# A change to a kernel

A Trainium2 kernel in raw Bass. Each change is traced through the code before it is run; then its result is given, and at the end why.

## The inputs

The reference program's inputs, by name, type and shape:

~~~text
L0_attn_x: float32 [4, 1024, 512]
L0_attn_wq: float32 [512, 512]
L0_attn_wk: float32 [512, 512]
L0_attn_wv: float32 [512, 512]
L0_attn_wo: float32 [512, 512]
L0_attn_bo: float32 [512]
L0_ffn_W1: float32 [2048, 512]
L0_ffn_b1: float32 [2048]
L0_ffn_W2: float32 [512, 2048]
L0_ffn_b2: float32 [512]
L1_attn_Wq: float32 [512, 512]
L1_attn_bq: float32 [512]
L1_attn_Wk: float32 [512, 512]
L1_attn_bk: float32 [512]
L1_attn_Wv: float32 [512, 512]
L1_attn_bv: float32 [512]
L1_attn_Wo: float32 [512, 512]
L1_attn_bo: float32 [512]
L1_ffn_W0: float32 [2048, 512]
L1_ffn_bias0: float32 [2048]
L1_ffn_W1: float32 [512, 2048]
L1_ffn_bias1: float32 [512]
~~~

## The kernel

This version passes the check below. Parts that the changes do not touch are left out, as marked.

~~~python
from contextlib import ExitStack
from dataclasses import dataclass
from dataclasses import dataclass
import numpy as np
import concourse.bass as bass
from concourse import mybir
F32 = mybir.dt.float32
F32R = mybir.dt.float32r
F16 = mybir.dt.float16
BF16 = mybir.dt.bfloat16
ALU = mybir.AluOpType
ACT = mybir.ActivationFunctionType
AX = mybir.AxisListType
P = 128
BATCH, SEQ, D, HID = 4, 1024, 512, 2048
# ... lines 16 to 18 left out
HT = HID // P
CH = 512
NCH = BATCH * SEQ // CH
CT = CH // P
# ... lines 23 to 27 left out
QMAX = 7.0
LIN_EPS = 1e-6
TERN = 0.05
ROUND = 12582912.0
FLOOR = -3.0e38
LINE = 2048
class Program(ExitStack):
# ... lines 35 to 42 left out
    def semaphore(self, name, start=0, by=None):
# ... lines 44 to 51 left out
class Phase(ExitStack):
# ... lines 53 to 55 left out
    def semaphore(self, name, start=0):
# ... lines 57 to 69 left out
def bank_counts(name, size, before=0):
    return [(f"{name}_filled{k}", 1 + len(range(k, before, size))) for k in range(size)] + [(f"{name}_freed{k}", 1) for k in range(size)]
def f32(ap):
    return ap.bitcast(F32)
# ... lines 74 to 138 left out
def phase_qkv0(nc, program, psum, ident, x_t, wq, wk, wv, q_dram, k_dram, v_dram, ffn_w, first, qk_stored, v_stored):
# ... lines 140 to 145 left out
    with Phase(program) as ctx:
        sb = lambda n, s, d: ctx.enter_context(nc.sbuf_tensor(n, s, d))
        sem = ctx.semaphore
# ... lines 149 to 200 left out
        with nc.Block() as block:
# ... lines 202 to 406 left out
            def _(dve):
# ... lines 408 to 449 left out
                def body(b, last):
# ... lines 451 to 455 left out
                    for c in range(2):
                        for j in range(2 * GROUPS):
# ... lines 458 to 461 left out
                            dve.tensor_tensor(qk_out[:, j % 4, 1, :], psum[:, 2 + j % 6, :], f32(qk_out[:, j % 4, 0, :]),
                                              ALU.subtract).then_inc(qk_lo, 1)
# ... lines 464 to 500 left out
def phase_attention(nc, program, psum, ident, q_dram, k_dram, v_dram, o_dram, ffn_w, first, qkv_stored, tern, kept, tmp, after, ahead):
# ... lines 502 to 524 left out
    with Phase(program, ahead) as ctx:
        sb = lambda n, s, d: ctx.enter_context(nc.sbuf_tensor(n, s, d))
        sem = ctx.semaphore
# ... lines 528 to 576 left out
        SHORT = [(1, 0, t, g) for t in range(CT) for g in range(HPG)]
        LONG = [(1, 1, t, g) for t in range(CT) for g in range(HPG)]
        BEHIND = 5
        ROUND = SHORT[:BEHIND] + [(0, 1, None, None)] + SHORT[BEHIND:] + LONG[:BEHIND] + [(1, 0, None, None)] + LONG[BEHIND:]
# ... lines 581 to 585 left out
        def ring():
# ... lines 587 to 595 left out
            for u in range(NU):
                at += -at % N_BANKS if u % 2 == 0 else 0
                k = head = 0
                for _, order in STEPS:
                    for what in order:
# ... lines 601 to 604 left out
                        elif what == "e":
                            take(("e", u, k), n_banks(ROUND[k]))
# ... lines 607 to 636 left out
        with nc.Block() as block:
            @block.gpsimd
            def _(pool):
# ... lines 640 to 647 left out
                def ternarize(i, n, last):
# ... lines 649 to 651 left out
                    pool.sem_inc(passed, 1)
# ... lines 653 to 655 left out
                    pool.sem_inc(passed, 1)
                    pool.tensor_tensor(out, tiles(above[n], n), tiles(below[n], n), ALU.subtract).then_inc(tern_step, 1)
                    pool.wait_ge(tern_step, before + 3)
                    pool.sem_inc(passed, 1)
                    pool.tensor_tensor(tiles(below[n], n), tiles(w, n), f32(out), ALU.mult).then_inc(tern_step, 1)
                    pool.wait_ge(tern_step, before + 4)
                    if not last:
                        pool.sem_inc(passed, 1)
                        load_raw(i + 1, n)
                def fold_kept(i, n, fold):
# ... lines 666 to 668 left out
                    pool.sem_inc(passed, 1)
                    pool.tensor_tensor(dst, below[n][:, 0:half], below[n][:, half:2 * half], ALU.add).then_inc(tern_step, 1)
# ... lines 671 to 674 left out
                def body(i, last):
                    for s in range(2):
                        for n in range(N_STEPS):
# ... lines 678 to 682 left out
                            for g in range(HPG):
                                for at, (c, j, q0, col) in enumerate(diagonal(n)):
                                    blk = probs[:, n % 2, g, col:col + P]
                                    if at == 0:
                                        pool.wait_ge(p_ready, 2 + 2 * ST_PER_UNIT * i + ST_PER_UNIT * s + HPG * n + g + 1)
                                        pool.sem_inc(passed, 1)
# ... lines 689 to 747 left out
            def _(pe):
# ... lines 749 to 814 left out
                def entry(u, s, k, end):
                    if not end:
                        e = ROUND[k]
# ... lines 818 to 835 left out
                pe.sem_inc(ones_done, 2)
# ... lines 837 to 855 left out
            def _(act):
                act.sem_inc(p_ready, 2)
                act.sem_inc(o_read, 1)
# ... lines 859 to 886 left out
            def _(dve):
                def maximum(at, banks, e, u):
# ... lines 889 to 904 left out
                    if not isinstance(at, int):
                        dve.sem_inc(passed, 1)
# ... lines 907 to 914 left out
                def normalize(u, c, part):
# ... lines 916 to 927 left out
                    else:
# ... lines 929 to 931 left out
                        dve.tensor_tensor(o_out[:, c, :], o_raw[:, :], recip[:, :], ALU.mult).then_inc(o_normed, 1)
                def entries(u, s, first, to):
                    for k in range(first, to):
                        at = PER_ROUND * u + k
                        maximum(at, banks_of(s, "e", k), ROUND[k], u)
# ... lines 937 to 941 left out
                def split_projection():
# ... lines 943 to 945 left out
                    for stage, loaded, hi, lo in ((w_stage, w_loaded, after.w_hi, after.w_lo), (o_stage, oo_loaded, after.o_hi, after.o_lo)):
                        dve.wait_ge(loaded, 32)
                        for k in range(2):
                            part = slice(2 * k, 2 * k + 2)
# ... lines 950 to 952 left out
                            dve.tensor_tensor(flat(lo[:, part, :]), stage[k], f32(flat(hi[:, part, :])), ALU.subtract).then_inc(lo_done, 1)
                    low = slice(HD, HD + 1)
                    dve.wait_ge(bias_loaded, 32)
                    dve.tensor_copy(after.bias, bias_stage).then_inc(hi_done, 1)
                    dve.wait_ge(hi_done, 5)
                    dve.tensor_tensor(after.bias[low, :], bias_stage[low, :], f32(after.bias[low, :]), ALU.subtract).then_inc(lo_done, 1)
# ... lines 959 to 980 left out
                for k in range(GROUPS):
                    dve.wait_ge(next_hi, k + 1)
                    dve.tensor_tensor(after.next_lo[:, k, :], after.o_in[:, k, :], f32(after.next_hi[:, k, :]), ALU.subtract).then_inc(next_lo, 1)
class Banks:
    def __init__(self, nc, ctx, name, psum, first, size, per_iter, before=0):
# ... lines 986 to 1007 left out
class LayerNorm:
    FROM = 2 * CT
    def __init__(self, nc, ctx, name):
        sem = lambda k: ctx.semaphore(f"{name}_{k}")
# ... lines 1012 to 1016 left out
        self.summed, self.got_stats, self.got_mean = sem("summed"), sem("got_stats"), sem("got_mean")
# ... lines 1018 to 1022 left out
    def pool_part(self, pool, n):
        pool.wait_ge(self.got_mean, n * CT + CT)
        pool.sem_inc(self.passed, 1)
        pool.tensor_scalar(self.vareps[:, :], self.meanvar[:, :, 1], LN_EPS, None, ALU.add).then_inc(self.eps_added, 1)
# ... lines 1027 to 1035 left out
    def statistics_of(self, dve, n, t, src):
        dve.wait_ge(self.summed, self.FROM + n * CT + t + 1)
        dve.bn_stats(self.stats[:, t, :], src(t)).then_inc(self.got_stats, 1)
    def aggregate(self, dve, n):
        dve.wait_ge(self.got_stats, n * CT + CT)
        dve.sem_inc(self.passed, 1)
        for t in range(CT):
            dve.bn_aggr(self.meanvar[:, t, :], self.stats[:, t, :]).then_inc(self.got_mean, 1)
    def normalize_tiles(self, dve, n, src, dst):
        dve.wait_ge(self.got_rstd, n + 1)
        for t in range(CT):
            dve.tensor_scalar(dst(t), src(t), self.meanvar[:, t, 0:1], self.rstd[:, t:t + 1],
                              ALU.subtract, ALU.mult).then_inc(self.normed, 1)
def rows(vec):
    return vec.rearrange("(o n) -> o n", o=1).to_broadcast([P, vec.shape[0]])
def phase_out0(nc, program, psum, ident, x, o_dram, x1_dram, tern, kept, alpha, got, ffn0_b1, b1c, ahead):
    NT = tern.shape[2]
    PIECES = 4
    with Phase(program, ahead) as ctx:
        sb = lambda n, s, d: ctx.enter_context(nc.sbuf_tensor(n, s, d))
        sem = ctx.semaphore
# ... lines 1057 to 1059 left out
        x1 = sb("p3_x1", [P, 2, CT, D], F32)
# ... lines 1061 to 1083 left out
        with nc.Block() as block:
            @block.sync
            def _(sp):
# ... lines 1087 to 1091 left out
                def body(b, last):
                    for c in range(2):
                        if not last:
                            sp.wait_ge(ln.summed, ln.FROM + 8 * b + 4 * c + 4)
                            sp.dma_start(xs[:, c, :, :], x_v[b + 1, c]).then_inc(x_loaded[c], 16)
                        elif c == 0:
                            sp.wait_ge(o_lo_done, 2 * BATCH)
                            sp.wait_ge(stored[0], 1 + 16 * b)
                            sp.dma_start(got.x1, x1_dram[0].rearrange("(t p) d -> p t d", p=P)).then_inc(next_loaded, 16)
                        sp.wait_ge(ln.normed, 8 * b + 4 * c + 4)
                        sp.dma_start(x1_dram[2 * b + c].rearrange("(t p) d -> p t d", p=P), x1[:, c, :, :]).then_inc(stored[c], 16)
# ... lines 1103 to 1141 left out
            def _(pe):
                for t in range(CT):
                    banks.fill(got.tile(pe, banks.bank(CT + t), o_hi[1], o_lo[1], t), CT + t)
                def body(b, last):
                    for c in range(2):
                        pe.wait_ge(o_lo_done, 2 * b + c + 3)
                        for t in range(CT):
                            m = CT * c + t
                            pe.wait_ge(ln.summed, ln.FROM + 8 * b + m + 1)
# ... lines 1151 to 1153 left out
                for k in range(KT):
                    pe.wait_ge(ln.summed, ln.FROM + 8 * (BATCH - 1) + k + 1)
                    for t in range(CT):
                        mm = pe.transpose(psum[:, k, t * P:(t + 1) * P], got.x1[:, t, k * P:(k + 1) * P], ident[:, :])
                    mm.then_inc(turned, 1)
                pe.wait_ge(ln.summed, ln.FROM + 8 * BATCH)
# ... lines 1160 to 1171 left out
            def _(dve):
                def o_split(b, c):
                    dve.wait_ge(o_hi_done, 2 * b + c + 1)
                    dve.tensor_tensor(o_lo[c], o_in[c], f32(o_hi[c]), ALU.subtract).then_inc(o_lo_done, 1)
                dve.sem_inc(ln.summed, ln.FROM)
                dve.tensor_reduce(totals[:, 0:2], kept[:, :, :, :].rearrange("p n i k -> p n (i k)"), AX.X, ALU.add).then_inc(reduced, 1)
                def body(b, last):
                    for c in range(2):
                        dve.wait_ge(x_loaded[c], 16 * b + 16)
                        dve.wait_ge(stored[c], 1 + 16 * b)
                        tile = lambda t: x1[:, c, t, :]
                        for t in range(CT):
                            m = CT * c + t
                            banks.wait_full(dve, b, m)
                            dve.tensor_tensor(x1[:, c, t, :], banks.bank(m), xs[:, c, t, :], ALU.add).then_inc(ln.summed, 1)
# ... lines 1187 to 1197 left out
                def next_x():
                    dve.wait_ge(counted, 2 * PIECES)
                    dve.tensor_reduce(totals[:, 2:4], counts[:, :, :], AX.X, ALU.add).then_inc(reduced, 1)
                    for k in range(KT):
                        dve.wait_ge(xt_hi, k + 1)
                        dve.tensor_tensor(got.xT_lo[:, k, :], psum[:, k, :], f32(got.xT_hi[:, k, :]), ALU.subtract).then_inc(xt_lo, 1)
# ... lines 1204 to 1209 left out
                dve.tensor_tensor(alpha[:, :], psum[:, 0, 0:2], per_count[:, 2:4], ALU.mult).then_inc(alpha_step, 1)
def phase_ffn0(nc, program, psum, ident, tern, kept, alpha, b1c, b2, got, x1_dram, y_dram, y_stored, after, ahead):
    with Phase(program, ahead) as ctx:
        sb = lambda n, s, d: ctx.enter_context(nc.sbuf_tensor(n, s, d))
        sem = ctx.semaphore
# ... lines 1215 to 1218 left out
        BL = 32
        pieces, turned = got.x1.rearrange("p t d -> p (t d)"), after.x1
        h = sb("p4_h", [P, 2, CH], F32)
        h_hi = sb("p4_h_hi", [P, 2, CH], F32R)
        h_lo = sb("p4_h_lo", [P, 2, CH], F32R)
        ys = after.ys[:, 1, :].rearrange("p (t d) -> p t d", t=CT)
# ... lines 1225 to 1228 left out
        H = Banks(nc, ctx, "p4_hbank", psum, 4, 2, 2 * HT, before=1)
        max_bank = psum[:, 6, 0:P]
        passed = sem("p4_passed")
        next_loaded = sem("p4_next_loaded")
        bias_loaded, x_loaded, cleared = sem("p4_bias_loaded"), sem("p4_x_loaded"), sem("p4_cleared")
        x_turned = sem("p4_x_turned")
        xt_hi, xt_lo = sem("p4_xt_hi", KT), sem("p4_xt_lo", 2 + KT)
        hh_done, hl_done = sem("p4_h_hi_done"), sem("p4_h_lo_done", 2)
        h_used = sem("p4_h_used", 1)
        y_done, y_maxed, run_max = sem("p4_y_done"), sem("p4_y_maxed"), sem("p4_run_max")
        w_loaded = [sem(f"p4_w_loaded{c}") for c in range(2)]
        w_hi_done, w_lo_done = sem("p4_w_hi_done"), sem("p4_w_lo_done", 2)
        max_turned, quant_step = sem("p4_max_turned"), sem("p4_quant_step")
        w_half = lambda ap, b, c: ap[:, bass.ds(b, 1), 2 * c:2 * c + 2, :].rearrange("p o k n -> p (o k n)")
        ctx.clear_former()
        with nc.Block() as block:
            @block.sync
            def _(sp):
# ... lines 1247 to 1249 left out
                def load_x(chunk):
                    for q in range(P // BL):
                        for k in range(KT):
                            to = pieces[q * BL:(q + 1) * BL, k * CH:(k + 1) * CH].rearrange("j (m i) -> j m i", i=BL)
                            cols = slice(k * P + q * BL, k * P + (q + 1) * BL)
                            sp.dma_start(to, x1_dram[chunk].rearrange("(m j) d -> j m d", j=BL)[:, :, cols]).then_inc(x_loaded, 16)
                load_x(1)
                def body(b, last):
# ... lines 1258 to 1263 left out
                    if last:
                        sp.wait_ge(y_stored, 1 + 32 * b)
                        sp.dma_start(after.ys[:, 0, :].rearrange("p (t d) -> p t d", t=CT),
                                     y_dram[0].rearrange("(t p) d -> p t d", p=P)).then_inc(next_loaded, 16)
                        sp.wait_ge(xt_lo, 2 + 2 * KT * BATCH)
                        sp.dma_start(after.x1[:, :].rearrange("p (t d) -> p t d", t=CT),
                                     x1_dram[0].rearrange("(t p) d -> p t d", p=P)).then_inc(next_loaded, 16)
                    for c in range(2):
                        if not last:
                            sp.wait_ge(x_turned, KT * (2 * b + c + 1))
                            load_x(2 * b + c + 2)
                        sp.wait_ge(y_maxed, 8 * b + 4 * c + 4)
                        sp.dma_start(y_dram[2 * b + c].rearrange("(t p) d -> p t d", p=P), ys[:, :, :]).then_inc(y_stored, 16)
                batches(sp, body)
                sp.wait_ge(next_loaded, 32)
# ... lines 1279 to 1285 stand in the diff
            @block.scalar
            def _(act):
                def x_hi(b, c, k):
                    act.wait_ge(x_turned, 8 * b + KT * c - KT + k + 1)
                    act.activation(xT_hi[c][:, k, :], turned[:, k * CH:(k + 1) * CH], ACT.Copy).then_inc(xt_hi, 1)
                def body(b, last):
                    for c in range(2):
                        for t in range(HT):
                            m = HT * c + t
                            H.wait_full(act, b, m)
                            act.wait_ge(hl_done, 2 * HT * b + m + 1)
                            H.free(act.activation(h[:, t % 2, :], H.bank(m), ACT.Gelu, bias=b1c[:, t:t + 1], scale=alpha[:, 0:1]), m)
                            if t == 1:
                                Y.wait_filled(act, CT - 1, 2 * b + c)
                            else:
                                act.wait_ge(h_used, 1 + (HT - 1) * (2 * b + c) + max(0, t - 1))
                            act.sem_inc(passed, 1)
                            H.wait_freed(act, m % 2, HT * b + m // 2 + 1)
                            act.activation(h_hi[:, t % 2, :], h[:, t % 2, :], ACT.Copy).then_inc(hh_done, 1)
# ... lines 1305 to 1311 left out
            def _(pe):
                def hidden(b, c, t):
                    if t == 0:
                        pe.wait_ge(xt_lo, 2 + 8 * b + 4 * c + 4)
                    m = HT * c + t
                    H.wait_free(pe, b, m)
                    H.fill(got.hidden(pe, H.bank(m), xT_hi[c], xT_lo[c], tern[:, 0, :], t), m)
                def body(b, last):
                    def to_y(c, t):
                        pe.wait_ge(hl_done, 2 + 2 * HT * b + HT * c + t + 1)
                        for a in range(CT):
                            m = CT * c + a
                            if t == 0:
                                Y.wait_free(pe, b, m)
                            tok = slice(a * P, (a + 1) * P)
                            for part, src in enumerate((h_hi, h_lo)):
                                mm = pe.matmul(Y.bank(m), src[:, t % 2, tok], tern2[:, t, :], start=(t == 0 and part == 0),
                                               stop=(t == HT - 1 and part == 1))
                            if t == HT - 1:
                                Y.fill(mm, m)
                        if t < HT - 1:
                            mm.then_inc(h_used, 1)
# ... lines 1334 to 1344 left out
            def _(dve):
# ... lines 1346 to 1348 left out
                def x_lo(b, c, k):
                    m = KT * c + k
                    dve.wait_ge(xt_hi, 8 * b + m + 1)
                    dve.tensor_tensor(xT_lo[c][:, k, :], turned[:, k * CH:(k + 1) * CH], f32(xT_hi[c][:, k, :]), ALU.subtract).then_inc(xt_lo, 1)
                def turn(chunk):
                    dve.wait_ge(x_loaded, 16 * KT * (P // BL) * chunk)
                    dve.wait_ge(xt_lo, 2 + KT * chunk)
                    for k in range(KT):
                        part = slice(k * CH, (k + 1) * CH)
                        dve.transpose(turned[:, part], pieces[:, part]).then_inc(x_turned, 1)
                def body(b, last):
                    for c in range(2):
                        if not (c and last):
                            turn(2 * b + c + 1)
                        if not last:
                            dve.wait_ge(w_hi_done, 2 * b + c + 1)
                            dve.tensor_tensor(w_half(after.w_lo, b, c), w_stage[:, c, :], f32(w_half(after.w_hi, b, c)),
                                              ALU.subtract).then_inc(w_lo_done, 1)
# ... lines 1367 to 1372 stand in the diff
                                m = CT * c + a
                                Y.wait_full(dve, b, m)
                                Y.free(dve.scalar_tensor_tensor(out=ys[:, a, :], in0=Y.bank(m), scalar=alpha[:, 1:2], in1=b2r[:, :],
                                                                op0=ALU.mult, op1=ALU.add), m)
                            if a > 0:
                                Y.wait_freed(dve, a - 1, 2 * b + c + 1)
                                dve.tensor_reduce(y_abs[:, a - 1:a], ys[:, a - 1, :], AX.X, ALU.max,
# ... lines 1380 to 1385 left out
                quant = after.quant
                dve.wait_ge(max_turned, 1)
                dve.tensor_reduce(quant[:, 0:1], max_bank, AX.X, ALU.max).then_inc(quant_step, 1)
                dve.wait_ge(quant_step, 1)
                dve.tensor_scalar(quant[:, 1:2], quant[:, 0:1], 1.0 / QMAX, FP4_EPS, ALU.mult, ALU.add).then_inc(quant_step, 1)
                dve.wait_ge(quant_step, 2)
                dve.reciprocal(quant[:, 2:3], quant[:, 1:2]).then_inc(quant_step, 1)
@dataclass
class Handover:
# ... lines 1395 to 1397 left out
    ys: object
    x1: object
    quant: object
@dataclass
class LastLayer:
# ... lines 1403 to 1411 left out
    x2: object
# ... lines 1413 to 1418 left out
    FIRST = 4
    def hidden(self, pe, bank, c, t):
        return partials(pe, bank, [(w[k][:, t * P:(t + 1) * P], self.xT[:, c, k, :]) for k in range(KT) for w in (self.w0_hi, self.w0_lo)])
def phase_linear_attention(nc, program, psum, ident, got, y_dram, y_stored, x1_dram, wo, bq, bk, bv, bo, decay_row, decay_col, residual, x3_dram, after, ahead):
    TT = SEQ // P
    EXT = P + HPG
    with Phase(program, ahead) as ctx:
        sb = lambda n, s, d: ctx.enter_context(nc.sbuf_tensor(n, s, d))
        sem = ctx.semaphore
        y_loaded = [sem("p5_y_loaded0", 16), sem("p5_y_loaded1")]
        x1_loaded = sem("p5_x1_loaded", 16)
# ... lines 1430 to 1433 left out
        ys, x1, quant = got.ys, got.x1, got.quant
        x2 = after.x2
        aT_hi = after.xT
        aT_lo = sb("p5_aT_lo", [P, 2, KT, CH], F32R)
        qT = sb("p5_qT", [P, GROUPS, SEQ], F32)
        ks = after.rows
        vs = sb("p5_v", [P, TT, GROUPS, HPG, HD + 1], F32)
        kv = sb("p5_kv", [P, GROUPS, EXT], F32)
        o_tok = ks
        den = sb("p5_den", [P, 2, HEADS], F32)
# ... lines 1444 to 1449 stand in the diff
        dec_r = sb("p5_decay_row", [P, SEQ], F32)
        dec_c = sb("p5_decay_col", [P, TT], F32)
        load_w, split_hi, split_lo, _, w_done, n_w = split_loader(
            nc, ctx, "p5_w", ks[:, :, :].rearrange("p (s k) n -> p s (k n)", s=4), halves(wo, wo_hi[:, :, :], wo_lo[:, :, :]))
        ln_a = LayerNorm(nc, ctx, "p5_ln_a")
# ... lines 1455 to 1466 left out
        rounding = sem("p5_rounding")
# ... lines 1468 to 1484 left out
        tok = lambda t: slice(t * P, (t + 1) * P)
# ... lines 1486 to 1488 left out
        def load_y(eng, b, c):
            eng.dma_start(by_tile(ys[:, c, :]), tiles(y_dram[2 * b + c])).then_inc(y_loaded[c], 16)
        def load_x1(eng, b, c):
            eng.dma_start(by_tile(x1[:, :]), tiles(x1_dram[2 * b + c])).then_inc(x1_loaded, 16)
        ctx.clear_former()
        with nc.Block() as block:
            @block.sync
            def _(sp):
# ... lines 1497 to 1500 left out
                for n, vec in enumerate((bk, bv, bo)):
                    sp.dma_start(bias[:, n, :], rows(vec)).then_inc(consts_loaded, 16)
                sp.dma_start(dec_r[:, :], rows(decay_row)).then_inc(consts_loaded, 16)
                sp.dma_start(dec_c[:, :], decay_col).then_inc(consts_loaded, 16)
                sp.wait_ge(ln_a.summed, ln_a.FROM + CT)
# ... lines 1506 to 1508 left out
                def load_next(b):
                    sp.wait_ge(ln_a.summed, ln_a.FROM + 8 * b + 8)
# ... lines 1511 to 1523 left out
                def body(b, last):
                    if last:
                        load_next(b)
                    for c in range(2):
                        sp.wait_ge(x2_biased, 2 * b + c + 1)
                        sp.dma_start(tiles(residual[2 * b + c]), chunk(x2, c)).then_inc(residual_stored[c], 16)
                    if last:
                        load_weights(b)
                    for c in range(2):
                        sp.wait_ge(residual_stored[c], 16 * b + 16)
                        sp.sem_inc(passed, 1)
                        sp.wait_ge(t_lo, 1 + 16 * b + 8 + 4 * c + 4)
                        sp.sem_inc(passed, 1)
# ... lines 1537 to 1539 left out
                        sp.dma_start(tiles(x3_dram[2 * b + c]), chunk(ks, c)).then_inc(x3_stored[c], 16)
                batches(sp, body)
                sp.wait_ge(next_loaded, 32)
                sp.wait_ge(b0_loaded, 16)
            @block.gpsimd
            def _(pool):
# ... lines 1546 to 1551 stand in the diff
                build(6, pool.memset(vs.rearrange("p t g h e -> p (t g h) e")[:, :, HD:HD + 1], 1.0))
                build(7, pool.memset(eps[:, :], LIN_EPS))
                build(8, pool.memset(ident16[:, :], 0.0))
                build(9, pool.affine_select(out=ident16[:, :], in_=ident16[:, :], compare_op=ALU.not_equal, fill=1.0, base=0,
                                             pattern=[[-1, P]], channel_multiplier=1))
                ln_a.setup(pool)
                ln_b.setup(pool)
                for c in range(2):
                    ln_a.pool_part(pool, c)
                pool.wait_ge(ln_a.normed, 2 * CT)
                split_lo(pool)
                pool.wait_ge(consts_loaded, 16 * 6)
                def body(b, last):
                    def add_bias(c):
                        pool.wait_ge(t_lo, 1 + 16 * b + 4 * c + 4)
                        part = chunk(x2, c)
                        pool.tensor_tensor(part, part, bias[:, 2:3, :].to_broadcast([P, CT, D]), ALU.add).then_inc(x2_biased, 1)
                    add_bias(0)
                    for c in range(2):
                        for g in range(GROUPS):
# ... lines 1572 to 1574 left out
                            pool.tensor_tensor(q, q, dec_r[:, c * CH:(c + 1) * CH], ALU.mult).then_inc(q_done, 1)
                        if c == 0:
                            add_bias(1)
                        for t in range(CT * c, CT * c + CT):
                            pool.wait_ge(k_biased, 8 * b + t + 1)
                            pool.sem_inc(ln_a.passed, 1)
                            pool.tensor_scalar(ks[:, t, :], ks[:, t, :], 0.0, dec_c[:, t:t + 1], ALU.max, ALU.mult).then_inc(k_done, 1)
                        if not last:
                            ln_a.pool_part(pool, 2 * b + 2 + c)
                    for c in range(2):
                        ln_b.pool_part(pool, 2 * b + c)
                batches(pool, body)
            @block.scalar
            def _(act):
                def part_hi(b, c, entry):
# ... lines 1590 to 1595 stand in the diff
                act.wait_ge(built, 7)
                def body(b, last):
                    if not last:
                        act.wait_ge(ln_a.summed, ln_a.FROM + 8 * b + 8)
                        for c in range(2):
# ... lines 1601 to 1607 left out
                    for c in range(2):
                        if c == 1:
                            part_hi(b, 1, a_x)
                        if c == 1 and not last:
                            act.wait_ge(ln_a.summed, ln_a.FROM + 8 * b + 12)
                            load_x1(act, b + 1, 1)
                        for g in range(GROUPS):
                            m = b_q(c, g)
                            B.wait_full(act, b, m)
                            act.activation(qT[:, g, c * CH:(c + 1) * CH], B.bank(m), ACT.Relu, bias=bq_c[:, g:g + 1]).then_inc(q_relu, 1)
                    if last:
                        next_hi(0, KT)
                    for t in range(TT):
                        if t >= 2:
                            act.wait_ge(den_inv, 8 * b + t - 1)
                        for half in range(2):
                            A.wait_full(act, b, a_o(t, half))
                            act.activation(den[:, t % 2, half * 2 * HPG:(half + 1) * 2 * HPG], heads_33(A.bank(a_o(t, half))[:, 0:2 * EXT])[:, :, HD],
                                           ACT.Identity, bias=eps[:, 0:1]).then_inc(den_eps, 1)
# ... lines 1627 to 1639 left out
            def _(pe):
# ... lines 1641 to 1659 left out
                def x2_transposes(b, c):
                    pe.wait_ge(ln_a.normed, 8 * b + 4 * c + 4)
                    transposes(b, c, a_x, lambda t: x2[:, CT * c + t, :])
                pe.wait_ge(ln_a.got_stats, 1)
                for _ in range(18):
                    pe.transpose(A.bank(0)[:, tok(0)], ident[:, :], ident[:, :])
                for t in range(CT):
                    pe.wait_ge(ln_a.normed, t + 1)
                    for k in range(KT):
                        mm = pe.transpose(A.bank(a_x(0, k))[:, tok(t)], x2[:, t, tok(k)], ident[:, :])
                        if t == CT - 1:
                            A.fill(mm, a_x(0, k))
                def body(b, last):
                    def free_b(m):
                        prev = m - 4
                        if prev < 0:
                            pe.wait_ge(ln_b.summed, 8 * b + 4 + m + 1)
# ... lines 1677 to 1679 left out
                        else:
                            pe.wait_ge(ln_b.summed, ln_b.FROM + 8 * b + prev - b_out(0) + 1)
# ... lines 1682 to 1690 left out
                    everything = slice(0, D)
# ... lines 1692 to 1757 left out
            def _(dve):
                dve.sem_inc(ln_a.summed, ln_a.FROM)
                dve.sem_inc(ln_b.summed, ln_b.FROM)
                def quantize(b, c):
                    y = ys[:, c, :]
                    dve.wait_ge(y_loaded[c], 16 * b + 16)
                    dve.tensor_scalar(y, y, quant[:, 2:3], ROUND, ALU.mult, ALU.add).then_inc(rounding, 1)
                    dve.wait_ge(rounding, 6 * b + 3 * c + 1)
                    dve.tensor_scalar(y, y, -ROUND, QMAX, ALU.add, ALU.min).then_inc(rounding, 1)
                    dve.wait_ge(rounding, 6 * b + 3 * c + 2)
                    dve.tensor_scalar(y, y, -QMAX, quant[:, 1:2], ALU.max, ALU.mult).then_inc(rounding, 1)
                def add_x1(b, c, first=False):
                    dve.wait_ge(rounding, 6 * b + 3 * c + 3)
                    dve.wait_ge(x1_loaded, 32 * b + 16 * c + 16)
                    if not first:
                        dve.wait_ge(residual_stored[c], 16 * b)
                    for t in range(CT):
                        cols = slice(t * D, (t + 1) * D)
                        dve.tensor_tensor(x2[:, CT * c + t, :], ys[:, c, cols], x1[:, cols], ALU.add).then_inc(ln_a.summed, 1)
                x2_tile = lambda c: (lambda t: x2[:, CT * c + t, :])
                def part_lo(b, c, entry, first):
# ... lines 1779 to 1787 stand in the diff
                dve.wait_ge(built, 7)
                dve.wait_ge(consts_loaded, 16 * 6)
                def body(b, last):
                    def keys(c):
                        if c == 0:
                            dve.wait_ge(w_done, n_w)
                        dve.wait_ge(x3_stored[c], 1 + 16 * b)
                        for t in range(CT):
                            B.wait_full(dve, b, b_k(c, t))
                            dve.tensor_tensor(ks[:, CT * c + t, :], B.bank(b_k(c, t)), bias[:, 0, :], ALU.add).then_inc(k_biased, 1)
                    def values(c):
                        for t in range(CT):
# ... lines 1800 to 1802 left out
                            dve.tensor_tensor(to, heads(B.bank(b_v(c, t))), heads(bias[:, 1, :]), ALU.add).then_inc(v_done, 1)
                    def next_lo(first, to):
                        for n in range(first, to):
                            dve.wait_ge(raw_hi, n + 1)
                            raw, hi, lo = [flat(part) for part in parts[n]]
                            dve.tensor_tensor(lo, raw, f32(hi), ALU.subtract).then_inc(raw_lo, 1)
                    if not last:
                        quantize(b + 1, 0)
                    part_lo(b, 1, a_x, 0)
                    for c in range(2):
                        keys(c)
                        if not last:
                            add_x1(b + 1, c)
# ... lines 1816 to 1823 left out
                        if c == 0 and not last:
                            ln_a.find_statistics(dve, 2 * b + 2, x2_tile(0))
                            ln_a.normalize_tiles(dve, 2 * b + 2, x2_tile(0), x2_tile(0))
                            quantize(b + 1, 1)
                    for g in range(GROUPS):
                        bank = A.bank(a_kv(g))
                        A.wait_full(dve, b, a_kv(g))
                        dve.tensor_tensor(heads_33(kv[:, g, :]), bank[:, None, 0:HD + 1].to_broadcast([P, HPG, HD + 1]), heads_33(same_head[:, :]),
                                          ALU.mult).then_inc(kv_done, 1)
                    for t in range(TT):
# ... lines 1834 to 1838 left out
                        for half in range(2):
# ... lines 1840 to 1842 left out
                            dve.tensor_tensor(o_tok[:, t, at:at + 2 * P].rearrange("p (a e) -> p a e", e=HD), halves[half][:, :, 0:HD],
                                              inv[:, :, None].to_broadcast([P, 2 * HPG, HD]), ALU.mult).then_inc(o_done, 1)
# ... lines 1845 to 1848 left out
                    if not last:
                        ln_a.find_statistics(dve, 2 * b + 3, x2_tile(1))
                    for c in range(2):
                        dve.wait_ge(residual_loaded[c], 16 * b + 16)
                        x3_tile = lambda t: ks[:, CT * c + t, :]
                        for t in range(CT):
                            m = b_out(CT * c + t)
                            B.wait_full(dve, b, m)
                            dve.tensor_tensor(x3_tile(t), B.bank(m), x3_tile(t), ALU.add).then_inc(ln_b.summed, 1)
# ... lines 1858 to 1864 left out
                        if c == 0 and not last:
                            part_lo(b + 1, 0, a_x, 0)
                            ln_a.normalize_tiles(dve, 2 * b + 3, x2_tile(1), x2_tile(1))
                batches(dve, body)
def phase_ffn1(nc, program, psum, b1, got, x3_dram, out, ahead):
    with Phase(program, ahead) as ctx:
        sb = lambda n, s, d: ctx.enter_context(nc.sbuf_tensor(n, s, d))
        sem = ctx.semaphore
# ... lines 1873 to 1883 left out
        blocks = [slice(t, t + 2) for t in range(got.FIRST, HT, 2)]
# ... lines 1885 to 1889 left out
        h_done, h_used = sem("p6_h_done", 2), sem("p6_h_used", 1)
# ... lines 1891 to 1897 left out
        BL = 32
# ... lines 1899 to 1902 left out
        with nc.Block() as block:
            @block.sync
            def _(sp):
                tiles = lambda ap: ap.rearrange("(t p) d -> p t d", p=P)
                def load_pieces(chunk, pieces):
                    for q in range(P // BL):
                        for k in range(KT):
                            to = pieces[q * BL:(q + 1) * BL, k * CH:(k + 1) * CH].rearrange("j (m i) -> j m i", i=BL)
                            cols = slice(k * P + q * BL, k * P + (q + 1) * BL)
                            sp.dma_start(to, x3_dram[chunk].rearrange("(m j) d -> j m d", j=BL)[:, :, cols]).then_inc(x_split, 16)
# ... lines 1913 to 1924 left out
                def body(b, last):
                    for c in range(2):
# ... lines 1927 to 1929 left out
                        sp.wait_ge(ln.summed, ln.FROM + CT + 8 * b + 4 * c + 4)
# ... lines 1931 to 1933 left out
                        for n in range(parts):
                            part = slice(CT // parts * n, CT // parts * (n + 1))
# ... lines 1936 to 1940 left out
            def _(pool):
                ln.setup(pool)
                def body(b, last):
                    for c in range(2):
                        for t in range(HT):
                            m = HT * c + t
                            H.wait_freed(pool, m % 2, HT * b + m // 2 + 1)
                            pool.sem_inc(passed, 1)
                            if t == 1:
                                Y.wait_filled(pool, CT - 1, 2 * b + c)
                            else:
                                pool.wait_ge(h_used, 1 + (HT - 1) * (2 * b + c) + max(0, t - 1))
                            pool.sem_inc(passed, 1)
# ... lines 1954 to 1959 left out
                for a in range(SHARED):
                    Y.wait_freed(pool, a, NCH)
                    pool.tensor_tensor(res[:, a, :], x3[1][:, a * D:(a + 1) * D], e16[:, a, :], ALU.add).then_inc(last_added, 1)
                ln.pool_part(pool, NCH)
            @block.scalar
            def _(act):
# ... lines 1966 to 1968 left out
                def body(b, last):
                    for c in range(2):
                        for t in range(HT):
# ... lines 1972 to 1974 left out
                            H.free(act.activation(h16[:, t % 2, :], H.bank(m), ACT.Gelu, bias=b0c[:, t:t + 1]), m)
# ... lines 1976 to 1979 left out
            def _(pe):
# ... lines 1981 to 1986 left out
                def body(b, last):
                    def to_y(c, t):
# ... lines 1989 to 2000 left out
                        if t < HT - 1:
                            mm.then_inc(h_used, 1)
# ... lines 2003 to 2011 left out
            def _(dve):
                dve.sem_inc(ln.summed, ln.FROM + CT)
                dve.sem_inc(ln.got_stats, CT)
                dve.memset(ln.meanvar[:, :, :], 1.0).then_inc(ln.got_mean, CT)
                def turn(chunk, pieces):
# ... lines 2017 to 2020 left out
                    for k in range(KT):
                        part = slice(k * CH, (k + 1) * CH)
# ... lines 2023 to 2027 left out
                for i, at in enumerate(blocks):
# ... lines 2029 to 2038 left out
                    dve.tensor_tensor(lo, w, f32(hi), ALU.subtract).then_inc(w_done, 1)
                dve.wait_ge(bias_loaded, 16)
                def body(b, last):
                    for c in range(2):
                        for a in range(CT):
                            m = CT * c + a
                            Y.wait_full(dve, b, m)
                            Y.free(dve.tensor_tensor(e16[:, a, :], Y.bank(m), b1r[:, :], ALU.add), m)
# ... lines 2047 to 2049 left out
                        for a in range(SHARED if end else 0, CT):
                            Y.wait_freed(dve, a, 2 * b + c + 1)
                            dve.tensor_tensor(res[:, a, :], x3[c][:, a * D:(a + 1) * D], e16[:, a, :], ALU.add).then_inc(ln.summed, 1)
                        if end:
                            dve.wait_ge(last_added, SHARED)
                            dve.sem_inc(ln.summed, SHARED)
# ... lines 2056 to 2059 left out
def same_place(nc, stack, one, other, side="left"):
    with ExitStack() as alone:
        first = alone.enter_context(nc.sbuf_tensor(*one, side=side))
    return first, stack.enter_context(nc.sbuf_tensor(*other, side=side))
def build_program(nc, x, x_t, l0_wq, l0_wk, l0_wv, l0_wo, l0_bo, f0_w1, f0_b1, f0_w2, f0_b2,
# ... lines 2065 to 2071 left out
    x1_dram = nc.dram_tensor("x1", [NCH, CH, D], F32)
# ... lines 2073 to 2075 left out
    with Program(nc) as ctx:
# ... lines 2077 to 2082 left out
        ident16 = ctx.enter_context(nc.sbuf_tensor("ident16", [P, P], F16, side="right"))
        few("level", [P, (nc.sbuf_top - nc.sbuf_base) % LINE // 4])
        with ExitStack() as layer0:
# ... lines 2086 to 2104 left out
            bias, ones = sb("out0_bias", [P, D], F32R), sb("out0_ones", [P, D], F32R)
# ... lines 2106 to 2110 left out
            projection = Projection(l0_wo, l0_bo, w_parts[:, 0, :, :], w_parts[:, 1, :, :], bias[:, :], ones[:, 0:P], qst0[:, 0, :, :], qst0[:, 1, :, :],
                                    next_o[:, 0, :, :], next_o[:, 1, :, :], chunk, [ctx.semaphore(f"o_stored{c}", 1) for c in range(2)], [ctx.semaphore(f"x1_stored{c}", 1) for c in range(2)], chunk)
# ... lines 2113 to 2116 left out
            ahead = ctx.set_ahead(*bank_counts("p4_ybank", CT), *bank_counts("p4_hbank", 2, 1), ("p4_xt_hi", KT), ("p4_xt_lo", 2 + KT), ("p4_h_lo_done", 2),
                              ("p4_h_used", 1), ("p4_w_lo_done", 2))
# ... lines 2119 to 2123 left out
            ys, w0_3 = same_place(nc, handed, ("la_y", [P, 2, CT * D], F32), ("ffn1_w0_3", [P, 2, HID], F32R), "right")
            after = Handover(l1_wqkv, w_hi, w_lo, ys, far("la_x1", [P, CT * D], F32), far("la_quant", [P, 3], F32))
            ahead_la = ctx.set_ahead(*bank_counts("p5_abank", 4), *bank_counts("p5_bbank", 4), ("p5_y_loaded0", 16), ("p5_x1_loaded", 16), ("p5_t_lo", 1))
            phase_ffn0(nc, ctx, psum, ident, tern, kept, alpha, b1c, f0_b2, projection, x1_dram, y_dram, y_stored, after, ahead)
        sb = lambda n, s, d: ctx.enter_context(nc.sbuf_tensor(n, s, d))
        x2, w1_first = same_place(nc, ctx, ("la_x2", [P, SEQ // P, D], F32), ("ffn1_w1_first", [P, 2, LastLayer.FIRST, D], F32R))
        x3_first, xT, shared_rows = sb("ffn1_x3", [P, CT * D], F32), sb("ffn1_xT", [P, 2, KT, CH], F32R), sb("ffn1_rows", [P, SEQ // P, D], F32)
        w0_tiles = [[w[:, k, :, :].rearrange("p k n -> p (k n)") for k in range(3)] + [w0_3[:, n, :]] for n, w in enumerate((after.w_hi, after.w_lo))]
        w0_raw = [raw_lo[:, k, :] for k in range(3)] + [after.ys[:, 1, :]]
        last = LastLayer(f1_w0, f1_w1, f1_b0, *w0_tiles, w1_first[:, 0, :, :], w1_first[:, 1, :, :], w0_raw, x2[:, LastLayer.FIRST:, :], x2,
                         [x3_first[:, :], after.x1[:, :]], xT, shared_rows, b0c[:, :], ident16, [ctx.semaphore(f"x3_stored{c}", 1) for c in range(2)])
# ... lines 2135 to 2165 left out
~~~

## The check

Each version is built for the chip and then run in the instruction-level simulator with its race detector on. The run must end, and the outputs must be finite and agree with the reference within bounds. A version can fail by a data race, a semaphore race, a deadlock, NaN or inf, wrong values, a read of memory that it has not written, or a refusal by the build. The simulator fills memory that was never written with NaN and refuses most reads of bytes that still belong to an earlier tile.

## Change 1, to the kernel above

~~~diff
--- before.py
+++ after.py
@@ -1279,7 +1279,7 @@
             @block.gpsimd
             def _(pool):
                 def body(b, last):
-                    for m in range(2 * HT):
+                    for m in range(2 * HT - 1 if last else 2 * HT):
                         pool.wait_ge(hh_done, 2 * HT * b + m + 1)
                         pool.tensor_tensor(h_lo[:, m % 2, :], h[:, m % 2, :], f32(h_hi[:, m % 2, :]), ALU.subtract).then_inc(hl_done, 1)
                 batches(pool, body)
@@ -1367,6 +1367,10 @@
                         if not (c and last):
                             for k in range(KT):
                                 x_lo(b + c, 1 - c, k)
+                        if c and last:
+                            m = 2 * HT - 1
+                            dve.wait_ge(hh_done, 2 * HT * b + m + 1)
+                            dve.tensor_tensor(h_lo[:, m % 2, :], h[:, m % 2, :], f32(h_hi[:, m % 2, :]), ALU.subtract).then_inc(hl_done, 1)
                         dve.wait_ge(y_stored, 1 + 32 * b + 16 * c)
                         for a in range(CT + 1):
                             if a < CT:
@@ -1444,6 +1448,8 @@
         rden = sb("p5_rden", [P, 2, HEADS], F32)
         same_head = sb("p5_same_head", [P, EXT], F32)
         eps = sb("p5_eps", [P, 1], F32)
+        minus_round = sb("p5_minus_round", [P, 1], F32)
+        round_built, limited, rounded = sem("p5_round_built"), sem("p5_limited"), sem("p5_rounded")
         heads_33 = lambda ap: ap.rearrange("p (a e) -> p a e", e=HD + 1)
         bq_c = sb("p5_bq", [P, GROUPS], F32)
         bias = sb("p5_bias", [P, 3, D], F32)
@@ -1546,6 +1552,7 @@
                 def build(n, ins):
                     ins.then_inc(built, 1)
                     pool.wait_ge(built, n)
+                pool.memset(minus_round[:, :], -ROUND).then_inc(round_built, 1)
                 build(1, pool.memset(same_head[:, :], 0.0))
                 for h in range(HPG):
                     build(2 + h, pool.memset(same_head[h * HD:(h + 1) * HD, h * (HD + 1):(h + 1) * (HD + 1)], 1.0))
@@ -1590,6 +1597,11 @@
                     for k in range(KT):
                         A.wait_full(act, b, entry(c, k))
                         act.activation(aT_hi[:, c, k, :], A.bank(entry(c, k)), ACT.Copy).then_inc(t_hi, 1)
+                act.wait_ge(round_built, 1)
+                for t in range(CT):
+                    cols = slice(t * D, (t + 1) * D)
+                    act.wait_ge(limited, t + 1)
+                    act.activation(ys[:, 0, cols], ys[:, 0, cols], ACT.Identity, bias=minus_round[:, 0:1]).then_inc(rounded, 1)
                 part_hi(0, 0, a_x)
                 split_hi(act)
                 act.wait_ge(consts_loaded, 16 * 6)
@@ -1779,9 +1791,27 @@
                     for k in range(KT):
                         dve.wait_ge(t_hi, 16 * b + first + KT * c + k + 1)
                         dve.tensor_tensor(aT_lo[:, c, k, :], A.bank(entry(c, k)), f32(aT_hi[:, c, k, :]), ALU.subtract).then_inc(t_lo, 1)
+                def first_chunk():
+                    y = ys[:, 0, :]
+                    dve.wait_ge(y_loaded[0], 16)
+                    dve.tensor_scalar(y, y, quant[:, 2:3], ROUND, ALU.mult, ALU.add).then_inc(rounding, 1)
+                    dve.wait_ge(rounding, 1)
+                    for t in range(CT):
+                        cols = slice(t * D, (t + 1) * D)
+                        dve.tensor_scalar(y[:, cols], y[:, cols], ROUND + QMAX, ROUND - QMAX, ALU.min, ALU.max).then_inc(limited, 1)
+                    dve.sem_inc(rounding, 2)
+                    dve.wait_ge(x1_loaded, 16)
+                    for t in range(CT):
+                        cols = slice(t * D, (t + 1) * D)
+                        dve.wait_ge(rounded, t + 1)
+                        dve.scalar_tensor_tensor(out=x2[:, t, :], in0=y[:, cols], scalar=quant[:, 1:2], in1=x1[:, cols],
+                                                 op0=ALU.mult, op1=ALU.add).then_inc(ln_a.summed, 1)
                 for c in range(2):
-                    quantize(0, c)
-                    add_x1(0, c, True)
+                    if c == 0:
+                        first_chunk()
+                    else:
+                        quantize(0, c)
+                        add_x1(0, c, True)
                     ln_a.vector_part(dve, c, x2_tile(c), x2_tile(c))
                     if c == 0:
                         part_lo(0, 0, a_x, 0)
~~~

### Trace

1. Hunks in order.
 - ffn0 pool: the last batch runs `m` over 31 trips instead of 32. Touches `h_lo`, `hl_done`.
 - ffn0 dve: in the last batch at `c == 1`, a wait on `hh_done` and the `h_lo` subtraction for m = 31 are added, incrementing `hl_done`.
 - Attention declarations: `minus_round` [P, 1] and the semaphores `round_built`, `limited`, `rounded`.
 - Attention pool: a memset of `minus_round` to -ROUND.
 - Attention act: four in-place Identity activations on `ys[:, 0, cols]`.
 - Attention dve: `first_chunk` replaces `quantize(0, 0)` and `add_x1(0, 0, True)`. Touches `ys`, `x2`, `rounding`, `limited`, `ln_a.summed`.

2. Counts of `hl_done`. It is declared as `sem("p4_h_lo_done", 2)`, so it starts at 2. HT = 16, so each batch adds 32. For b = 0, 1, 2 pool adds 96, giving 98. In the last batch (b = 3) pool adds 31 and dve adds 1, giving 130. The last PE wait is `2 + 2 * HT * b + HT * c + t + 1` = 2 + 96 + 16 + 15 + 1 = 130. The total therefore agrees, and there is no hang from a missing count.

3. Could the dve wait close a cycle? At c = 1, dve waits for `hh_done` >= 96 + 31 + 1 = 128, which act reaches at t = 15. For that, act needs `h_used` >= 1 + 15 * 7 + 14 = 120, which is PE's `to_y(1, 13)`. That needs the pool increment for m = 29, and Y banks already freed by dve at c = 0. None of these waits on the new dve instruction, and the Y evacuation of c = 1 follows it. No cycle appears.

4. Do the two increments of `hl_done` have an order? Pool's m = 30 instruction waits for `hh_done` >= 96 + 30 + 1 = 127. Dve's m = 31 instruction waits for `hh_done` >= 128. Both counts come from act, so dve's wait shows that act finished m = 31, not that pool finished m = 30.

5. Does act itself carry pool's m = 30 completion? Before Gelu for m = 31, act runs `act.wait_ge(hl_done, 2 * HT * b + m + 1)` = 128. With the start of 2, 128 means 126 subtractions, which is 96 + 30, so m = 0 to 29 of the last batch. That protects `h[:, 1, :]`, last read by pool at m = 29; it does not cover m = 30. The next wait, `h_used` >= 120, covers PE's t = 13 and so again only m = 29. `H.wait_freed` concerns act's own Gelu. Nothing act awaits before its m = 31 Copy needs pool's m = 30.

6. What can happen at the end? After act's Copy for m = 30, `hh_done` is 127 and pool may start its subtraction of 512 fp32 columns. Meanwhile act runs Gelu and Copy for m = 31, using the other slot of `h` and `h_hi`, and `hh_done` becomes 128. Dve then subtracts into `h_lo[:, 1, :]`. The Trainium skill puts GpSimd's two-input elementwise work at about twice VectorE's time, and describes the engines as independent processors ordered only by semaphores. Dve's increment may arrive before pool's.

7. Which wait does this meet? PE's `to_y(1, 14)` in the last batch waits for 2 + 96 + 16 + 14 + 1 = 129. After m = 29 the value is 128. The step to 129 is intended to be pool's write of `h_lo[:, 0, :]` for m = 30. The dve increment for m = 31 also takes 128 to 129. PE could then read slot 0 of `h_lo` while pool is still writing it. One wait can be met by either of two unordered increments from different engines.

8. Might earlier dve instructions order it? At `c and last` the calls `turn` and `x_lo` are skipped, and weight splitting is skipped when `last`. The Y waits behind dve concern c = 0. The following wait on `y_stored` comes after the subtraction. No printed dve wait reaches pool's m = 30. Lines 1305 to 1311 are left out, but they follow act's `hh_done` increment for m = 31 inside the loop body or after it; they do not gate the Copy shown.

9. Data side of the moved write. Slot 1 of `h_lo` is free: act's wait on `h_used` >= 120 shows PE finished t = 13, and dve inherits that through `hh_done`. Slot 1 of `h` and `h_hi` is written by act before `hh_done` 128. The dve write itself is therefore ordered; the shared count is the fault.

10. `first_chunk` arithmetic. Module ROUND is 12582912.0; the list named ROUND is local to another phase. The first instruction rounds by adding ROUND. The limits ROUND + 7 and ROUND - 7 are integers exact in fp32. Identity adds -ROUND, then the value is scaled by `quant[:, 1:2]` and x1 is added. This matches the old clamp after subtraction.

11. `first_chunk` semaphores. `rounding` reaches 1, is awaited, then `sem_inc` 2 makes 3; `quantize(0, 1)` waits for 4 and 5, as before. `limited` goes 1 to 4 from dve and is awaited in order by act; `rounded` goes 1 to 4 back. The in-place act write follows dve's write of the same columns and precedes dve's read. `y_loaded[0]` and `x1_loaded` start at 16, matching the data loaded in ffn0.

12. `minus_round` is written by pool under `round_built`, and act waits for 1 before using it as a bias. Act's waits on `limited` need only dve's start, which needs nothing from act, so no cycle. The extra SBUF is 4 bytes per partition before any padding. Operands are SBUF fp32, legal on each engine.

13. Forecast: the attention part appears sound. The ffn0 part leaves `hl_done` with two unordered incrementers just below PE's wait for 129. The ambiguity exists on every schedule as an ordering fact; the stale read of `h_lo` is only possible on some. A semaphore race is expected to be reported first, with a data race as the nearest alternative.

Verdict before the run: it fails with a semaphore race (chance of passing: 8 in 100).

### Result

The version failed with a semaphore race.

~~~text
SemaphoreRace: DVE (I-9453) increments semaphore 136:p4_h_lo_done from 129 to 130 and is not ordered after PE (I-9249)'s wait for it >= 129, which can be met by Pool (I-7287) (incremented it to 129) and also by this update: on hardware the wait may pass after either.
~~~

## Trying a fix

Step 7 found it: PE's wait for 129 on `p4_h_lo_done` is meant for Pool's m = 30 increment, while DVE's m = 31 increment, reported as 129 to 130, is unordered with both. DVE must first wait for 96 + 31 + 2 = 129.

~~~diff
--- before.py
+++ after.py
@@ -1371,4 +1371,5 @@
                             m = 2 * HT - 1
                             dve.wait_ge(hh_done, 2 * HT * b + m + 1)
+                            dve.wait_ge(hl_done, 2 + 2 * HT * b + m)
                             dve.tensor_tensor(h_lo[:, m % 2, :], h[:, m % 2, :], f32(h_hi[:, m % 2, :]), ALU.subtract).then_inc(hl_done, 1)
                         dve.wait_ge(y_stored, 1 + 32 * b + 16 * c)
~~~

The new wait puts DVE's increment after every increment that PE's wait for 129 counts, so only Pool can meet that wait. Pool's m = 30 needs `hh_done` 127 and nothing from this DVE instruction, so no cycle appears. The final count stays 130. The remaining risk is a fault in the attention hunk that the first report hid; its printed counts and slot reuse agree, although left-out load lines matter there. Chance of passing: 88 in 100.

The patched version passed the check.

The run confirms the repair for the whole version in the simulator; it was not run on a chip, and neither the ffn0 part nor the attention part was tested alone. The patch cures the fault and gives up the overlap of Pool's m = 30 subtraction with DVE's m = 31. "DVE must first wait" is too strong: a separate semaphore for DVE's write, awaited by PE's `to_y(1, 15)`, would also order it.

## Why change 1 failed

For a wait for at least a count, an increment that the wait did not count is safe when it is ordered after the wait, or after the increments that the wait counted. DVE's had neither order. Before the change Pool alone incremented `hl_done`, one subtraction after another, so each step of the count named one finished write.

A chip could be harmed: the engines are unsynchronized, so if DVE finishes first, PE's matmul may read slot 0 of `h_lo` before Pool has written m = 30. That wrong result is not run.

The trace in hindsight. The forecast was right. Steps 4 to 7 decided it and hold. Step 8 rested partly on lines left out, and its reason for setting lines 1305 to 1311 aside is not sound: any of them inside the loop body may also run at an earlier t, before act's Copy for m = 31. The reported race shows that they give no such order. The pass of the patched version, which keeps `first_chunk`, bears out steps 10 to 12 in the simulator, though no run tested that hunk alone.

To carry over. When one instruction of a counted series moves to another engine but keeps the series' semaphore, check each wait for at least a count that does not count the moved increment: that increment is safe when it is ordered after the wait, or after the increments that the wait counts. A correct total does not tell a mid-count wait which write has finished.
